# A change to a kernel

A Trainium2 kernel in raw Bass. Each change is traced through the code before it is run; then its result is given, and at the end why.

## The inputs

From the reference program:

~~~python
kernel_name = 'mk_xattn_ffn_d1_seqx_r4_0d354f'
~~~

The reference program's inputs, by name, type and shape:

~~~text
x: float32 [4, 512, 256]
ctx_1024: float32 [4, 512, 256]
mask_Bx1x1xS2_ff0: float32 [4, 1, 1, 512]
L0_xattn_W_Q: float32 [16, 256, 64]
L0_xattn_W_K: float32 [16, 256, 64]
L0_xattn_W_V: float32 [16, 256, 64]
L0_xattn_W_O: float32 [16, 64, 256]
L0_xattn_b_Q: float32 [16, 64]
L0_xattn_b_K: float32 [16, 64]
L0_xattn_b_V: float32 [16, 64]
L0_xattn_b_O: float32 [256]
L0_ffn_shared_w1: float32 [512, 256]
L0_ffn_shared_w2: float32 [256, 512]
L0_ffn_expert_w1: float32 [8, 512, 256]
L0_ffn_expert_w2: float32 [8, 256, 512]
L0_ffn_router_w: float32 [8, 256]
L0_ffn_ln_gamma: float32 [256]
L0_ffn_ln_beta: float32 [256]
~~~

## The kernel

This version passes the check below. Parts that the changes do not touch are left out, as marked.

~~~python
from contextlib import ExitStack
import concourse.bass as bass
from concourse import mybir
F32 = mybir.dt.float32
F32R = mybir.dt.float32r
U32 = mybir.dt.uint32
I32 = mybir.dt.int32
ALU = mybir.AluOpType
ACT = mybir.ActivationFunctionType
AX = mybir.AxisListType
P = 128
B, S, D = 4, 512, 256
T = B * S
NT = T // P
# ... lines 15 to 20 left out
NE = 8
# ... lines 22 to 44 left out
def attention_seen_keys(nc, x, ctx_t, mask, wkqv, bkq_d, ident_d, zt, xh, xl, lowest, future):
    ctx = ExitStack()
    with ctx:
        def sb(name, shape, dt=F32):
            return ctx.enter_context(nc.sbuf_tensor(name, shape, dt))
        def sem(name):
            return ctx.enter_context(nc.semaphore(name))
# ... lines 52 to 85 left out
        s_const = sem("s_const")
        s_xin = [sem(f"s_xin{b}") for b in range(B)]
        s_mask, s_fut, s_low, s_tile = sem("s_mask"), sem("s_fut"), sem("s_low"), sem("s_tile")
        s_cin = [sem(f"s_cin{k}") for k in range(2)]
        s_zero, s_gp, s_tab, passed = sem("s_zero"), sem("s_gp"), sem("s_tab"), sem("passed")
        s_bn, s_agg, s_ve, s_rstd, s_xn = (sem(n) for n in ("s_bn", "s_agg", "s_ve", "s_rstd", "s_xn"))
        s_xt, s_xh, s_xl, s_chi, s_clo = (sem(n) for n in ("s_xt", "s_xh", "s_xl", "s_chi", "s_clo"))
        s_wkq, s_wv, s_skq, s_sv = (sem(n) for n in ("s_wkq", "s_wv", "s_skq", "s_sv"))
        s_proj, s_hi, s_lo = sem("s_proj"), sem("s_hi"), sem("s_lo")
        s_sc, s_dg, s_max, s_nm, s_exp, s_rc, s_nrm = (sem(n) for n in ("s_sc", "s_dg", "s_max", "s_nm", "s_exp", "s_rc", "s_nrm"))
        s_t, s_ph, s_pl, s_z, s_zc, s_za = (sem(n) for n in ("s_t", "s_ph", "s_pl", "s_z", "s_zc", "s_za"))
        s_zo = [sem("s_zo0"), sem("s_zo1")]
# ... lines 98 to 167 left out
        def _(pool):
# ... lines 169 to 212 left out
            for i in range(QT):
                pool.wait_ge(s_tile, i + 1)
                dg = madd[:, :, S_OFF[i] + P * i:S_OFF[i] + P * (i + 1)]
                pool.tensor_tensor(dg, dg, ignore[:].rearrange("p (o n) -> p o n", o=1).to_broadcast([P, B, P]), ALU.add).then_inc(s_tab, 1)
# ... lines 217 to 394 left out
        def _(dve):
# ... lines 396 to 399 left out
            def moments(b):
# ... lines 401 to 407 left out
                dve.tensor_scalar(var_eps[:, b % 2], mv[:, b % 2, :, 1], EPS, None, ALU.add).then_inc(s_ve, 1)
# ... lines 409 to 432 left out
            dve.tensor_scalar(future[:, :, 0:QT - 1], tilemax[:, :, 1:QT], IGNORE, W8, ALU.add, ALU.mult).then_inc(s_fut, 1)
            dve.wait_ge(s_tab, B)
            seen2 = seen[:].rearrange("p (a c) -> p a c", a=1).to_broadcast([P, 2, P])
            def low(turn, which, u, last_turn):
# ... lines 437 to 439 left out
                if which == K_:
                    dve.scalar_tensor_tensor(out=kl[:, u % 2, :], in0=src, scalar=bkq[:, K_:K_ + 1],
                                             in1=kh[:, u % 2, :].bitcast(F32), op0=ALU.add, op1=ALU.subtract).then_inc(s_lo, 1)
                elif which == Q_:
                    for s in range(2):
                        rows = slice(s * DH, (s + 1) * DH)
                        dve.scalar_tensor_tensor(out=ql[rows, u % 2, s, :], in0=src[rows, :], scalar=bkq[rows, Q_:Q_ + 1],
                                                 in1=qh[rows, u % 2, s, :].bitcast(F32), op0=ALU.add,
# ... lines 448 to 451 left out
            def hide_future(turn, n, part):
# ... lines 453 to 455 left out
                else:
                    dg = sps[:, 1:3, :].rearrange("p a c -> p (a c)")[:, 256:256 + 640 + P]
                    dg = bass.AP(dg.tensor, dg.offset, [list(dg.ap[0]), [640, 2], [1, P]])
                dve.tensor_tensor(dg, dg, seen2, ALU.mult).then_inc(s_dg, 1)
            def masked_max(turn, n):
# ... lines 461 to 463 left out
                for i in range(QT):
                    bank, col = SB_[i]
                    dve.tensor_tensor_reduce(out=sc[:, n % NSB, S_OFF[i]:S_OFF[i] + S_W[i]],
                                             in0=sps[:, bank, col:col + S_W[i]],
                                             in1=madd[:, u, S_OFF[i]:S_OFF[i] + S_W[i]],
                                             scale=1.0, scalar=-3.0e38, op0=ALU.add, op1=ALU.max,
# ... lines 470 to 485 left out
            def z_add(turn, n):
# ... lines 487 to 489 left out
                dve.tensor_tensor(zz[rows, u % 2, :], zps[DH:P, :], zz[rows, u % 2, :], ALU.add).then_inc(s_za, 1)
# ... lines 491 to 512 left out
def attention_all_keys(nc, ap, zt, xh, xl, lowest, future):
    ctx = ExitStack()
    with ctx:
        def sb(name, shape, dt=F32):
            return ctx.enter_context(nc.sbuf_tensor(name, shape, dt))
        def sem(name):
            return ctx.enter_context(nc.semaphore(name))
# ... lines 520 to 541 left out
        a_in, a_gp, a_near, a_count, a_again, passed = (sem(n) for n in (
            "a_in", "a_gp", "a_near", "a_count", "a_again", "a_passed"))
        a_ld, a_kqv, a_copy, a_vt, a_sc, a_vec, a_nm, a_exp, a_p, a_pt, a_ptc, a_z, a_out = (sem(n) for n in (
# ... lines 545 to 619 left out
        def _(dve):
            dve.memset(ones[:], 1.0).then_inc(a_near, 1)
            dve.scalar_tensor_tensor(out=near[:], in0=lowest[:], scalar=-W8 * FAR_BELOW, in1=future[:],
                                     op0=ALU.add, op1=ALU.is_lt).then_inc(a_near, 1)
            dve.wait_ge(a_near, 2)
            dve.tensor_reduce(nears[:], near[:].rearrange("p b i -> p (b i)"), AX.X, ALU.add).then_inc(a_near, 1)
# ... lines 626 to 631 left out
            def turn(hp, b, at):
# ... lines 633 to 640 left out
                link(dve.tensor_scalar(later[:], mask[:], IGNORE, W8, ALU.add, ALU.mult))
                dve.wait_ge(a_kqv, at(a_kqv, 1))
                for which in (0, 1):
                    dve.tensor_scalar(kqv[:, which, :], pps[:, which, :], bias[:, bass.ds(hp, 1), which], None, ALU.add).then_inc(a_copy, 1)
# ... lines 645 to 647 left out
                for g, (s, i) in enumerate(UNITS):
                    diag = slice(i * P, (i + 1) * P)
                    dve.wait_ge(a_sc, at(a_sc, g + 1))
                    if i:
                        link(dve.tensor_tensor(sc[:, 0:i * P], sps[:, 0:i * P], past[:, 0:i * P], ALU.add))
                    link(dve.tensor_tensor(sc[:, diag], sps[:, diag], seen[:], ALU.mult))
                    link(dve.tensor_tensor(sc[:, diag], sc[:, diag], ignore[:], ALU.add))
                    link(dve.tensor_tensor(sc[:, diag], sc[:, diag], past[:, diag], ALU.add))
# ... lines 656 to 668 left out
NB = NT + NE - 1
NA = NT + NB
NS = NT // 2
def feed_forward(nc, ap, zt, rows_in, rows_out, out):
    with ExitStack() as ctx:
        def sb(name, shape, dt=F32):
            return ctx.enter_context(nc.sbuf_tensor(name, shape, dt))
        keep = {
            "x2": sb("x2", [P, NT, D]),
            "h": sb("h", [P, NT, D]),
            "slot": sb("slot", [P, NT], U32),
            "prob": sb("prob", [P, NT]),
# ... lines 681 to 689 left out
        run_experts(nc, rows_in, rows_out, out, **keep)
def route(nc, ap, zt, rows_in, x2, h, slot, prob, expert, six, ident, t1, t2, s1, s2):
    ctx = ExitStack()
    with ctx:
        def sb(name, shape, dt=F32):
            return ctx.enter_context(nc.sbuf_tensor(name, shape, dt))
        def sem(name):
            return ctx.enter_context(nc.semaphore(name))
# ... lines 698 to 714 left out
        before = sb("before", [P, P])
# ... lines 716 to 719 left out
        hot = sb("hot", [P, NT, NE])
        count = sb("count", [P, 2, NT, NE])
        filled = sb("filled", [P, NE, NT])
        ends = sb("ends", [P, 2, NE])
        first = sb("first", [P, NE])
        pos = sb("pos", [P, NT, NE])
        fslot = sb("fslot", [P, NT])
        ended = sb("ended", [P, NB, NE])
        ends_before = sb("ends_before", [P, NB])
# ... lines 729 to 738 left out
        cps = last_ps[:, 256:512].rearrange("p (a t e) -> p a t e", a=2, t=NT)
        r_in, r_gp, r_x, r_bv, r_bo, passed, r_fill = (sem(n) for n in (
            "r_in", "r_gp", "r_x", "r_bv", "r_bo", "r_passed", "r_fill"))
        r_in2, r_x2 = sem("r_in2"), sem("r_x2")
        r_z = [sem("r_z0"), sem("r_z1")]
        r_w = [sem(f"r_w{k}") for k in range(3)]
        r_abs, r_add, r_sum, r_size, r_big, r_t, r_t2 = (sem(n) for n in (
            "r_abs", "r_add", "r_sum", "r_size", "r_big", "r_t", "r_t2"))
        r_o, r_res, r_dve, r_link, r_ve, r_pow, r_n2, r_hg, r_h, r_ht, r_hc, r_log, r_e, r_ez = (sem(n) for n in (
            "r_o", "r_res", "r_dve", "r_link", "r_ve", "r_pow", "r_n2", "r_hg", "r_h", "r_ht", "r_hc", "r_log", "r_e", "r_ez"))
        r_hot, r_cnt, r_tail, r_rows, r_hx = sem("r_hot"), sem("r_cnt"), sem("r_tail"), sem("r_rows"), sem("r_hx")
# ... lines 750 to 767 left out
        def _(sp):
# ... lines 769 to 779 left out
            sp.dma_start(x2[:, 0:QT], xv[:, 0:QT]).then_inc(r_x, 16)
# ... lines 781 to 783 left out
            sp.dma_start(x2[:, QT:], xv[:, QT:]).then_inc(r_x2, 16)
            turns(sp, turn)
            sp.wait_ge(r_gp, 1)
            sp.dma_start(rows_in[NS * P:(NS + NB) * P].rearrange("(n p) d -> p n d", p=P),
                         zero[:].rearrange("p (o d) -> p o d", o=1).to_broadcast([P, NB, D])).then_inc(r_fill, 16)
            sp.wait_ge(r_fill, 16)
        @block.gpsimd
        def _(pool):
# ... lines 792 to 807 left out
            def scale_shift(b):
# ... lines 809 to 813 left out
                pool.tensor_tensor(hx[:], hb, rows[:, 2:3, :].to_broadcast([P, QT, D]), ALU.add).then_inc(r_h, 1)
            def size_sums(b, k):
# ... lines 816 to 819 left out
                pool.tensor_tensor(wsum[:, k, 0:F], a1[:, 0], a1[:, 1], ALU.add).then_inc(r_add, 1)
                pool.tensor_tensor(wsum[:, k, F:], a2[:, 0], a2[:, 1], ALU.add).then_inc(r_add, 1)
                for j in range(2, FT):
                    wait_alone(pool, r_add, at(b, r_add, 4 * k + j), passed)
                    pool.tensor_tensor(wsum[:, k, F:], wsum[:, k, F:], a2[:, j], ALU.add).then_inc(r_add, 1)
            def less(b, k):
                wait_alone(pool, r_big, at(b, r_big, 4 * k + 4), passed)
                e = bass.ds(b * WK + k, 1)
# ... lines 828 to 906 left out
        def _(act):
# ... lines 908 to 911 left out
            def router_in(b, loop_half=False):
# ... lines 913 to 917 left out
                at_row = b * S if loop_half else (NB * P + b * S)
                act.dma_start(rows_in[bass.ds(at_row, S)].rearrange("(t p) d -> p t d", p=P),
# ... lines 920 to 938 left out
        def _(dve):
# ... lines 940 to 942 left out
            dve.tensor_tensor(rows[:, 0, :], rows[:, 0, :], wps[:, 1, 0:D], ALU.add).then_inc(r_bv, 1)
            def tile(v, b, t):
                return v[:, bass.ds(b * QT + t, 1), :].rearrange("p o d -> p (o d)")
            def residual(b, t):
                dve.wait_ge(r_o, at(b, r_o, t + 1))
                dve.tensor_tensor(tile(x2, b, t), ops[:, bank(t), 0:D], tile(x2, b, t), ALU.add).then_inc(r_res, 1)
            def norms(b):
                wait_alone(dve, r_res, at(b, r_res, QT), passed)
                for t in range(QT):
                    dve.bn_stats(stats[:, t, :], tile(x2, b, t)).then_inc(r_dve, 1)
# ... lines 953 to 956 left out
                dve.tensor_scalar(ve[:], mv[:, :, 1], 1.0 + EPS, EPS * EPS, ALU.mult, ALU.add).then_inc(r_ve, 1)
                dve.wait_ge(r_pow, at(b, r_pow, 1))
                for t in range(QT):
                    last = dve.tensor_scalar(tile(h, b, t), tile(x2, b, t), mv[:, t, 0:1], rstd[:, t:t + 1], ALU.subtract, ALU.mult)
                last.then_inc(r_n2, 1)
            def weights(b, k):
                e = bass.ds(b * WK + k, 1)
# ... lines 964 to 977 left out
            def softmax(b):
# ... lines 979 to 993 left out
                link(dve.tensor_reduce(es, e, AX.X, ALU.add))
# ... lines 995 to 997 left out
                link(dve.scalar_tensor_tensor(out=cand, in0=below, scalar=float(NE), in1=iota, op0=ALU.mult, op1=ALU.add))
# ... lines 999 to 1002 left out
                weights(b, 0)
                residual(b + 1, 0)
                weights(b, 1)
                residual(b + 1, 1)
                residual(b + 1, 2)
                weights(b, 2)
                residual(b + 1, 3)
                norms(b + 1)
                softmax(b)
            dve.wait_ge(r_x, 16)
            for t in range(QT):
                residual(0, t)
            norms(0)
            dve.wait_ge(r_x2, 16)
            turns(dve, turn)
            softmax(B - 1)
            dve.wait_ge(r_cnt, 1)
            done = [0]
            def link(ins):
                done[0] += 1
                ins.then_inc(r_tail, 1)
                dve.wait_ge(r_tail, done[0])
            rank, total = cps[:, 0], cps[:, 1]
            link(dve.tensor_copy(count[:, 0], total))
            src, dst = 0, 1
            for k in (1, 2, 4, 8):
                link(dve.tensor_copy(count[:, dst, 0:k], count[:, src, 0:k]))
                link(dve.tensor_tensor(count[:, dst, k:], count[:, src, k:], count[:, src, 0:NT - k], ALU.add))
                src, dst = dst, src
            counts = count[:, src, NT - 1, :]
            link(dve.scalar_tensor_tensor(out=filled[:], in0=numbers[:, 0:NT].rearrange("p (o n) -> p o n", o=1).to_broadcast([P, NE, NT]),
                                          scalar=float(P), in1=counts.rearrange("p (n o) -> p n o", o=1).to_broadcast([P, NE, NT]),
                                          op0=ALU.mult, op1=ALU.is_lt))
            link(dve.tensor_reduce(first[:], filled[:], AX.X, ALU.add))
            link(dve.tensor_copy(ends[:, 0], first[:]))
            a, z = 0, 1
            for k in (1, 2, 4):
                link(dve.tensor_copy(ends[:, z, 0:k], ends[:, a, 0:k]))
                link(dve.tensor_tensor(ends[:, z, k:], ends[:, a, k:], ends[:, a, 0:NE - k], ALU.add))
                a, z = z, a
            end = ends[:, a].rearrange("p (o n) -> p o n", o=1)
            link(dve.tensor_tensor(first[:], ends[:, a], first[:], ALU.subtract))
            link(dve.tensor_tensor(pos[:], count[:, src], total, ALU.subtract))
            link(dve.tensor_tensor(pos[:], pos[:], rank, ALU.add))
            link(dve.scalar_tensor_tensor(out=pos[:], in0=first[:].rearrange("p (o n) -> p o n", o=1).to_broadcast([P, NT, NE]),
                                          scalar=float(P), in1=pos[:], op0=ALU.mult, op1=ALU.add))
            link(dve.tensor_tensor(pos[:], pos[:], hot[:], ALU.mult))
            link(dve.tensor_reduce(fslot[:], pos[:], AX.X, ALU.add))
            link(dve.tensor_scalar(slot[:], fslot[:], float(NS * P), None, ALU.add))
            link(dve.tensor_tensor(ended[:], numbers[:, 0:NB].rearrange("p (n o) -> p n o", o=1).to_broadcast([P, NB, NE]),
                                   end.to_broadcast([P, NB, NE]), ALU.is_ge))
            link(dve.tensor_reduce(ends_before[:], ended[:], AX.X, ALU.add))
            link(dve.tensor_scalar(fexp[:], numbers[:], 0.0, None, ALU.mult))
            link(dve.tensor_scalar(fexp[:, NS:NS + NB], ends_before[:], 1.0, float(NE), ALU.add, ALU.min))
            link(dve.tensor_copy(expert[:], fexp[:]))
            link(dve.scalar_tensor_tensor(out=two[:], in0=fexp[:, 1:], scalar=16.0, in1=fexp[:, 0:NA - 1], op0=ALU.mult, op1=ALU.add))
            link(dve.scalar_tensor_tensor(out=rest[:], in0=two[:, 4:], scalar=256.0, in1=two[:, 2:NA - 3], op0=ALU.mult, op1=ALU.add))
            link(dve.scalar_tensor_tensor(out=six[:], in0=rest[:], scalar=256.0, in1=two[:, 0:NA - 5], op0=ALU.mult, op1=ALU.add))
            assert done[0] == TAIL, done[0]
TAIL = 33
def run_experts(nc, rows_in, rows_out, out, x2, h, slot, prob, expert, six, ident, t1, t2, s1, s2):
    ctx = ExitStack()
    with ctx:
        def sb(name, shape, dt=F32):
            return ctx.enter_context(nc.sbuf_tensor(name, shape, dt))
        def ps(name):
            return ctx.enter_context(nc.psum_tensor(name, [P, 2, 512], F32))
        def sem(name):
            return ctx.enter_context(nc.semaphore(name))
        hb = sb("hb", [P, 2, D])
        hh, hl = sb("hh", [P, 2, KT, P], F32R), sb("hl", [P, 2, KT, P], F32R)
        zf = sb("zf", [P, 2, F])
        gf = sb("gf", [P, 2, F])
        gh, gl = sb("gh", [P, 2, FT, P], F32R), sb("gl", [P, 2, FT, P], F32R)
        yb = sb("yb", [P, 2, D])
        ysh = sb("ysh", [P, NT, D])
        yrt = sb("yrt", [P, NT, D])
        hps, fps, gps, yps = ps("hps3"), ps("fps"), ps("gps"), ps("yps")
        f_ld = [sem("f_ld0"), sem("f_ld1")]
        f_st = [sem("f_st0"), sem("f_st1")]
# ... lines 1083 to 1089 stand in the diff
        BODY = (NA - 2 - LEAD.stop) // UN
        assert LEAD.stop + UN * BODY == NA - 2
        def after(eng, s, n):
            j, m = n
            if not isinstance(j, int) or UN * j + m >= 0:
                eng.wait_ge(s, j * UN + (m + 1))
        def after_dma(eng, s, n):
            j, m = n
            if not isinstance(j, int) or UN * j + m >= 0:
                eng.wait_ge(s[m % 2], j * (16 * UN // 2) + 16 * (m // 2 + 1))
        def there(n):
            j, m = n
            return not isinstance(j, int) or 0 <= UN * j + m < NA
        def number(n):
            return n[0] * UN + n[1]
        def schedule(eng, step, with_experts=False):
            def one(n):
                return eng.value_load(expert[0:1, bass.ds(number(n), 1)], min_val=0, max_val=NE)
            def at(m):
                return (lambda k: (0, m + k),) + ((one,) if with_experts else ())
            for m in LEAD:
                step(*at(m))
            with eng.Fori(0, BODY) as j:
                found = ()
                if with_experts:
                    w = eng.value_load(six[0:1, bass.ds(j * UN + LEAD.stop - 1, 1)], min_val=0, max_val=NE * 0x111111)
                    found = (lambda n: ((w >> 4 * (n[1] - LEAD.stop + 1)) & 15).with_bounds(min_val=0, max_val=NE),)
                for m in range(LEAD.stop, LEAD.stop + UN):
                    step(lambda k, m=m: (j, m + k), *found)
            for m in (NA - 2, NA - 1, NA):
                step(*at(m))
# ... lines 1121 to 1129 stand in the diff
                    store(n)
                n = i(4)
                if there(n):
                    if isinstance(n[0], int) and n[1] == NS:
                        sp.wait_ge(f_sct, 16 * NT)
                    after(sp, f_ht, i(2))
                    sp.dma_start(hb[:, n[1] % 2], rows_in.rearrange("(n p) d -> n p d", p=P)[number(n)]).then_inc(f_ld[n[1] % 2], 16)
            for m in LEAD:
                step(lambda k, m=m: (0, m + k))
# ... lines 1139 to 1168 stand in the diff
                n = i(2)
                if there(n):
                    k = n[1] % 2
                    after_dma(pe, f_ld, n)
                    after(pe, f_hl, i(0))
                    for kt in range(KT):
                        last = pe.transpose(hps[:, k, kt * P:(kt + 1) * P], hb[:, k, kt * P:(kt + 1) * P], ident[:])
                    last.then_inc(f_ht, 1)
                n = i(1)
                if there(n):
                    k = n[1] % 2
                    e = block_expert(n)
                    after(pe, f_hl, n)
                    after(pe, f_z, i(-1))
                    parts = [(v, kt) for kt in range(KT) for v in (hh, hl)]
                    for v, kt in parts:
                        last = pe.matmul(fps[:, k, :], v[:, k, kt, :], t1[:, bass.ds(e, 1), kt, :].rearrange("p o n -> p (o n)"),
                                         start=((v, kt) == parts[0]), stop=((v, kt) == parts[-1]))
                    last.then_inc(f_f, 1)
                n = i(0)
                if there(n):
                    k = n[1] % 2
                    after(pe, f_silu, n)
                    after(pe, f_gl, i(-2))
                    for j in range(FT):
                        last = pe.transpose(gps[:, k, j * P:(j + 1) * P], gf[:, k, j * P:(j + 1) * P], ident[:])
                    last.then_inc(f_gt, 1)
                n = i(-1)
                if there(n):
                    k = n[1] % 2
                    e = block_expert(n)
                    after(pe, f_gl, n)
                    after(pe, f_yb, i(-3))
                    parts = [(v, j) for j in range(FT) for v in (gh, gl)]
                    for v, j in parts:
                        last = pe.matmul(yps[:, k, 0:D], v[:, k, j, :], t2[:, bass.ds(e, 1), j, :].rearrange("p o n -> p (o n)"),
                                         start=((v, j) == parts[0]), stop=((v, j) == parts[-1]))
                    last.then_inc(f_y, 1)
            schedule(pe, step, True)
        @block.scalar
        def _(act):
            def step(i):
                n = i(2)
                if there(n):
                    k = n[1] % 2
                    after(act, f_ht, n)
                    after(act, f_f, i(0))
                    act.activation(hh[:, k].rearrange("p t n -> p (t n)"), hps[:, k, 0:D], ACT.Copy).then_inc(f_hh, 1)
                n = i(0)
                if there(n):
                    k = n[1] % 2
                    after(act, f_gt, n)
                    after(act, f_y, i(-2))
                    act.activation(gh[:, k].rearrange("p t n -> p (t n)"), gps[:, k, :], ACT.Copy).then_inc(f_gh, 1)
                n = i(1)
                if there(n):
                    k = n[1] % 2
                    after(act, f_z, n)
                    after(act, f_gt, i(-1))
                    act.activation(gf[:, k], zf[:, k], ACT.Silu).then_inc(f_silu, 1)
            schedule(act, step)
        @block.vector
        def _(dve):
            def step(i, block_expert):
                n = i(2)
                if there(n):
                    k = n[1] % 2
                    after(dve, f_hh, n)
                    dve.tensor_tensor(hl[:, k].rearrange("p t n -> p (t n)"), hps[:, k, 0:D],
                                      hh[:, k].bitcast(F32).rearrange("p t n -> p (t n)"), ALU.subtract).then_inc(f_hl, 1)
                n = i(1)
                if there(n):
                    k = n[1] % 2
                    e = block_expert(n)
                    after(dve, f_f, n)
                    after(dve, f_silu, i(-1))
                    dve.tensor_tensor(zf[:, k], fps[:, k, :], s1[:, bass.ds(e, 1), :].rearrange("p o n -> p (o n)"), ALU.mult).then_inc(f_z, 1)
                n = i(0)
                if there(n):
                    k = n[1] % 2
                    after(dve, f_gh, n)
                    dve.tensor_tensor(gl[:, k].rearrange("p t n -> p (t n)"), gps[:, k, :],
                                      gh[:, k].bitcast(F32).rearrange("p t n -> p (t n)"), ALU.subtract).then_inc(f_gl, 1)
                n = i(-1)
                if there(n):
                    k = n[1] % 2
                    e = block_expert(n)
                    after(dve, f_y, n)
# ... lines 1257 to 1270 stand in the diff
    import numpy as _np
    import concourse.bacc as _bacc
    from concourse import mybir as _mybir
    from concourse.bass_utils import run_bass_kernel_spmd as _run
    a = {k: _np.asarray(v) for k, v in inputs.items()}
    c = _np.ascontiguousarray
    wkqv = _np.stack([a[f"L0_xattn_W_{n}"] for n in "KQV"])
    wkqv = wkqv.reshape(3, HP, 2, KT, P, DH).transpose(1, 4, 0, 3, 2, 5)
    bkq = _np.stack([a[f"L0_xattn_b_{n}"] for n in "KQ"]).reshape(2, HP, P).transpose(2, 1, 0)
    ffn = "L0_ffn_"
    w1 = _np.concatenate([a[ffn + "shared_w1"][None], a[ffn + "expert_w1"]]).reshape(NE + 1, F, KT, P).transpose(0, 3, 2, 1)
    w2 = _np.concatenate([a[ffn + "shared_w2"][None], a[ffn + "expert_w2"]]).reshape(NE + 1, D, FT, P).transpose(0, 3, 2, 1)
    arrays = {
        "x": c(a["x"].reshape(T, D)),
        "ctx_t": c(a["ctx_1024"].reshape(T, KT, P).transpose(2, 1, 0)),
        "mask": c(_np.broadcast_to(a["mask_Bx1x1xS2_ff0"].reshape(B, 1, S), (B, P, S))),
        "wkqv": c(wkqv.reshape(HP, P, 3, KT, P)),
        "bkq": c(bkq),
        "bv": c(a["L0_xattn_b_V"].reshape(HP, P).T),
        "ident": _np.eye(P, dtype=_np.float32),
        "wo": c(a["L0_xattn_W_O"].reshape(HP, P, D).transpose(1, 0, 2)),
        "rows": c(_np.broadcast_to(_np.stack([a["L0_xattn_b_O"], a[ffn + "ln_gamma"], a[ffn + "ln_beta"]]), (P, 3, D))),
        "w": c(_np.concatenate([w1.reshape(NE + 1, P, KT * F), w2.reshape(NE + 1, P, FT * D)], axis=2)),
        "wr": c(a[ffn + "router_w"].reshape(NE, KT, P).transpose(2, 1, 0)),
    }
    nc = _bacc.Bacc("TRN2", target_bir_lowering=False, num_devices=1)
    ap = {n: nc.dram_tensor(f"in_{n}", v.shape, _mybir.dt.from_np(v.dtype), kind="ExternalInput").ap() for n, v in arrays.items()}
    out = nc.dram_tensor("out", (T, D), _mybir.dt.float32, kind="ExternalOutput").ap()
    zt = nc.dram_tensor("zt", (HP, P, T), _mybir.dt.float32, kind="Internal").ap()
    attention(nc, ap, zt)
    rows_in, rows_out = (nc.dram_tensor(n, (NA * P, D), _mybir.dt.float32, kind="Internal").ap() for n in ("rows_in", "rows_out"))
    feed_forward(nc, ap, zt, rows_in, rows_out, out)
    r = _run(nc, [{f"in_{n}": v for n, v in arrays.items()}], core_ids=[0])
    return _np.asarray(r.results[0]["out"]).reshape(B, S, D)
~~~

## The check

Each version is built for the chip and then run in the instruction-level simulator with its race detector on. The run must end, and the outputs must be finite and agree with the reference within bounds. A version can fail by a data race, a semaphore race, a deadlock, NaN or inf, wrong values, a read of memory that it has not written, or a refusal by the build. The simulator fills memory that was never written with NaN and refuses most reads of bytes that still belong to an earlier tile.

## Change 1, to the kernel above

~~~diff
--- before.py
+++ after.py
@@ -1083,7 +1083,7 @@
         f_ht, f_hh, f_hl, f_f, f_z, f_silu, f_gt, f_gh, f_gl, f_y, f_yb, passed = (sem(n) for n in (
             "f_ht", "f_hh", "f_hl", "f_f", "f_z", "f_silu", "f_gt", "f_gh", "f_gl", "f_y", "f_yb", "f_passed"))
         f_sh = [sem(f"f_sh{k}") for k in range(NS + 1)]
-        f_rt, f_sct = sem("f_rt"), sem("f_sct")
+        f_rt, f_sct = [sem("f_rt0"), sem("f_rt1")], sem("f_sct")
         f_mid, f_sum, f_out = sem("f_mid"), sem("f_sum"), sem("f_out")
         UN = 4
         LEAD = range(-4, NS - 3)
@@ -1121,9 +1121,14 @@
         block = ctx.enter_context(nc.Block())
         @block.sync
         def _(sp):
+            sh = rows_out.rearrange("(t p) d -> p t d", p=P)
             def store(n):
                 after(sp, f_yb, n)
                 sp.dma_start(rows_out.rearrange("(n p) d -> n p d", p=P)[number(n)], yb[:, n[1] % 2]).then_inc(f_st[n[1] % 2], 16)
+            def fetch_first_half():
+                for n in (NS - 2, NS - 1):
+                    sp.wait_ge(f_st[n % 2], 16 * (n // 2 + 1))
+                sp.dma_start(ysh[:, 0:NS], sh[:, 0:NS]).then_inc(f_sh[0], 16)
             def step(i):
                 n = i(-2)
                 if there(n):
@@ -1139,30 +1144,27 @@
             with sp.Fori(0, BODY - 1) as j:
                 for m in range(LEAD.stop, LEAD.stop + UN):
                     step(lambda k, m=m: (j, m + k))
+            fetch_first_half()
             for m in range(LEAD.stop + UN * (BODY - 1), NA + 2):
                 step(lambda k, m=m: (0, m + k))
-            sh = rows_out.rearrange("(t p) d -> p t d", p=P)
-            for n in (NS - 2, NS - 1):
-                sp.wait_ge(f_st[n % 2], 16 * (n // 2 + 1))
-            sp.dma_start(ysh[:, 0:NS], sh[:, 0:NS]).then_inc(f_sh[0], 16)
             for t in range(NS, NT):
                 n = NB + t
                 sp.wait_ge(f_st[n % 2], 16 * (n // 2 + 1))
                 sp.dma_start(ysh[:, t], sh[:, n]).then_inc(f_sh[t - NS + 1], 16)
-            for t in range(NT):
-                sp.wait_ge(f_sum, t + 1)
-                sp.dma_start(out.rearrange("(t p) d -> t p d", p=P)[t], x2[:, t, :]).then_inc(f_out, 16)
-            sp.wait_ge(f_out, 16 * NT)
+            for t in range(0, NT, 4):
+                sp.wait_ge(f_sum, t + 4)
+                sp.dma_start(out.rearrange("(t p) d -> p t d", p=P)[:, t:t + 4], x2[:, t:t + 4, :]).then_inc(f_out, 16)
+            sp.wait_ge(f_out, 16 * NT // 4)
         @block.gpsimd
         def _(pool):
             for t in range(NT):
                 pool.indirect_dma_start(rows_in, bass.IndirectOffsetOnAxis(ap=slot[:, t:t + 1], axis=0), h[:, t, :], None).then_inc(f_sct, 16)
+            pool.wait_ge(f_sh[0], 16)
+            pool.tensor_tensor(x2[:, 0:NS], x2[:, 0:NS], ysh[:, 0:NS], ALU.add).then_inc(f_mid, 1)
             for n in (NS + NB - 2, NS + NB - 1):
                 pool.wait_ge(f_st[n % 2], 16 * (n // 2 + 1))
             for t in range(NT):
-                pool.indirect_dma_start(yrt[:, t, :], None, rows_out[0:(NS + NB) * P], bass.IndirectOffsetOnAxis(ap=slot[:, t:t + 1], axis=0)).then_inc(f_rt, 16)
-            pool.wait_ge(f_sh[0], 16)
-            pool.tensor_tensor(x2[:, 0:NS], x2[:, 0:NS], ysh[:, 0:NS], ALU.add).then_inc(f_mid, 1)
+                pool.indirect_dma_start(yrt[:, t, :], None, rows_out[0:(NS + NB) * P], bass.IndirectOffsetOnAxis(ap=slot[:, t:t + 1], axis=0)).then_inc(f_rt[t // NS], 16)
         @block.tensor
         def _(pe):
             def step(i, block_expert):
@@ -1257,14 +1259,13 @@
                     after_dma(dve, f_st, i(-3))
                     dve.tensor_tensor(yb[:, k], yps[:, k, 0:D], s2[:, bass.ds(e, 1), :].rearrange("p o n -> p (o n)"), ALU.mult).then_inc(f_yb, 1)
             schedule(dve, step, True)
-            dve.wait_ge(f_rt, 16 * NT)
+            for t in range(NS, NT):
+                dve.wait_ge(f_sh[t - NS + 1], 16)
+                dve.tensor_tensor(x2[:, t, :], x2[:, t, :], ysh[:, t], ALU.add).then_inc(f_mid, 1)
+            dve.wait_ge(f_mid, 1 + NS)
             for t in range(NT):
-                if t < NS:
-                    dve.wait_ge(f_mid, 1)
-                else:
-                    dve.wait_ge(f_sh[t - NS + 1], 16)
-                    dve.tensor_tensor(x2[:, t, :], x2[:, t, :], ysh[:, t], ALU.add).then_inc(f_mid, 1)
-                    dve.wait_ge(f_mid, t - NS + 2)
+                if t % NS == 0:
+                    dve.wait_ge(f_rt[t // NS], 16 * NS)
                 dve.scalar_tensor_tensor(out=x2[:, t, :], in0=yrt[:, t], scalar=prob[:, t:t + 1], in1=x2[:, t, :],
                                          op0=ALU.mult, op1=ALU.add).then_inc(f_sum, 1)
 def kernel(**inputs):
~~~

### Trace

1. The diff, hunk by hunk.
- Semaphores: `f_rt` becomes the pair `f_rt0`, `f_rt1`; `f_sct` stays single.
- Sync, top: `sh` is defined earlier, and the waits plus the DMA into `ysh[:, 0:NS]` move into `fetch_first_half`.
- Sync, middle and end: `fetch_first_half()` runs between the `Fori` and the trailing steps. The output goes out in four DMAs of four tiles, on `f_sum` and `f_out`.
- Pool: the `f_sh[0]` wait and the add into `x2[:, 0:NS]` move ahead of the `f_st` waits and the gathers. Gathers increment `f_rt[t // NS]`.
- Vector: the eight second-half adds come first, then one wait `1 + NS` on `f_mid`, then the final multiply-adds with a wait on `f_rt` at each half.

2. Constants. T = 2048, so NT = 16, NE = 8, NB = 23, NA = 39, NS = 8. `LEAD` is -4..4, `LEAD.stop` is 5, and BODY = (37 - 5) / 4 = 8. Sync's `Fori(0, BODY - 1)` makes 7 trips, m from 5 to 32. The trailing range is 33..40. Blocks 0..7 are the first shared half, 8..30 the expert blocks and 31..38 the second shared half.

3. Does the moved fetch read rows that are already stored? A step stores n = m - 2, so after m = 32 stores 0..30 have been issued. The waits for n = 6 and 7 are `f_st[0] >= 16 * 4 = 64` and `f_st[1] >= 64`. Can a later store's partial increments supply the 64, the hazard the Trainium skill's DMA page describes for two DMAs in flight on one semaphore?
- Store n needs `after(sp, f_yb, n)`.
- The `yb` write for block n runs after `after_dma(dve, f_st, i(-3))`, whose block is n - 2 because the write uses `i(-1)`. That has the same parity.
- So store 8 cannot be issued before store 6's full count, and one store per semaphore is in flight. The value 64 means stores 0, 2, 4 and 6 have landed; odd blocks go the same way.

4. Is anything still in flight that overlaps the fetch? Stores 29 and 30 may be. They write blocks 29 and 30 of `rows_out`, while `sh[:, 0:NS]` covers rows 0..1023. Later stores write 31..38. All are disjoint. `ysh[:, 0:NS]` has no earlier reader or writer in the block, and later fetches write `ysh[:, t]` for t = 8..15. The destination [128, 8, 256] matches the source.

5. Can the early fetch or the early pool wait close a cycle?
- Sync waits at `f_st >= 64`, values reached long before m = 32: store 30 needs `f_yb` 30, which needs store 28. It does not stall on anything later.
- Pool first issues all 16 scatters on `f_sct`, and only then waits for `f_sh[0]`. Sync's `sp.wait_ge(f_sct, 16 * NT)` is met at m = 4, n = 8, in `LEAD`, and depends only on those scatters.
- No engine's `schedule` waits on `f_mid`, `f_rt` or `f_sum`. Vector takes them up after `schedule` ends.
- Pool's following waits are for n = 29 and 30: `f_st[1] >= 240` and `f_st[0] >= 256`. Those stores come from the loop and need no pool work after the scatters.
No cycle is found.

6. The early pool add. It reads `x2[:, 0:8]` and `ysh[:, 0:8]`, and writes `x2[:, 0:8]`. `f_sh[0]` takes one DMA, so 16 is its full count. While the experts run, no printed step of sync, PE, scalar or vector touches `x2`. Vector's second-half adds touch `x2[:, 8:16]`, disjoint. Both operands are SBUF, which GpSimd may access. The shared port with vector costs time by the Trainium skill's SBUF page, not correctness. The next pool instructions are waits and gathers, which read `slot` and write `yrt`; neither is an operand of the add.

7. The gathers. They read `rows_out[0:31 * 128]`. Blocks 8..30 have landed by the waits of step 5 together with the same-parity chain of step 3. Stores 31..38 may run beside them, outside that range. t = 0..7 increment `f_rt[0]` eight times, 128 in all; t = 8..15 do so on `f_rt[1]`. Vector waits at t = 0 and t = 8 for `16 * NS = 128`, the complete total of each. Several gathers share a semaphore, but only the total is waited for, so partial completions cannot pass early.

8. `f_mid`. Increments: one from pool, eight from vector, total 9. The wait is `1 + NS = 9`, all of them. The unordered mix from two engines cannot pass before every add has finished. This replaces the removed intermediate waits `f_mid >= 1` and `f_mid >= t - NS + 2`: each multiply-add reads an `x2` tile finished before 9 was reached. The vector page warns that same-engine read-after-write needs a semaphore; the wait on 9 gives it. Among the eight adds, tiles differ, so no hazard lies between neighbours.

9. `f_sh` indices in the vector loop: `t - NS + 1` runs 1..8, and `f_sh` has NS + 1 = 9 members. Sync issues those fetches for n = 31..38 on the same indices, each after its `f_st` wait: n = 31 needs `f_st[1] >= 256`, n = 38 needs `f_st[0] >= 320`. The even stores number 20, so 320 is reachable; the odd ones number 19, and n = 37 needs 304.

10. The output. For t = 0, 4, 8, 12 the waits are `f_sum >= 4, 8, 12, 16`. Only vector increments `f_sum`, one per tile in order, and the PSUM page calls its queue strict FIFO, so value 4 means tiles 0..3. The DMA reads `x2[:, t:t + 4, :]`, [128, 4, 256], and writes the view `p t d` with the same shape and row mapping t * 128 + p. While it reads, vector writes only higher tiles. `f_out` gets 4 * 16 = 64, and `16 * NT // 4` = 64. Each output row is written once.

11. Names and leftovers. Could a use of the old single `f_rt` remain? Its two uses, the gather and the vector wait, are both indexed. `sh` and `fetch_first_half` are defined before their calls. One semaphore is added, to about thirty in this function, against the 256 on the core, of which some are reserved. No SBUF or PSUM tensor grows. All DMAs are waited for by some engine before the block ends: stores 37 and 38 by sync, gathers by vector, outputs by sync.

12. Weighing. No step left a fault. The riskiest new access is the pool's write of `x2[:, 0:NS]` during the expert phase with vector's later read; `dve.wait_ge(f_mid, 1 + NS)` closes it, and `pool.wait_ge(f_sh[0], 16)` closes its input. The early fetch is closed by the `f_st` waits and the same-parity chain. The forecast is a pass.

Verdict before the run: it passes the check (chance of passing: 92 in 100).

### Result

The version passed the check.

## Why change 1 passed

A near version deadlocked:

~~~text
DeadlockException: Deadlock detected!
simulate(): machine quiescent with 6 timeline(s) still parked — deadlock:
  The program has branches, so an instruction said to be still to come may never run.
  Core 0: PL is stuck at I-4911 (TensorTensor, kernel.py:1164): f_sh0 (Sem222) is 0 and must be >= 16. Nothing found on this core adds to it.
  Core 0: DVE is stuck at I-6369 (EventSemaphore, just before kernel.py:1271): f_rt (Sem231) is 0 and must be >= 256. PL I-4916 (DMACopy, kernel.py:1168) would add 16, but comes 3 instructions after I-4911, where PL is stuck; 15 more instructions would add to it.
[cut]
~~~

From that version to this one (the hunks that bear on the fault; 4 others are left out):

~~~diff
--- before.py
+++ after.py
@@ -1136,6 +1136,4 @@
                 n = i(4)
                 if there(n):
-                    if isinstance(n[0], int) and n[1] == NS + UN * BODY - 1:
-                        fetch_first_half()
                     if isinstance(n[0], int) and n[1] == NS:
                         sp.wait_ge(f_sct, 16 * NT)
@@ -1147,4 +1145,5 @@
                 for m in range(LEAD.stop, LEAD.stop + UN):
                     step(lambda k, m=m: (j, m + k))
+            fetch_first_half()
             for m in range(LEAD.stop + UN * (BODY - 1), NA + 2):
                 step(lambda k, m=m: (0, m + k))
~~~

The easiest place to break was the moved fetch of `ysh[:, 0:NS]`. The Pool add now stands before the gathers and waits on `f_sh[0]`, so a missing fetch would stop Pool and everything behind it. What holds is the bare call `fetch_first_half()` between the `Fori` and the trailing steps: it is emitted once, under no condition.

The near version called it inside a step, under `if there(n):` and `n[1] == NS + UN * BODY - 1`. With NS = 8, UN = 4 and BODY = 8 that number is 39, and `there` demands a number below NA = 39. In the `Fori`, `n[0]` is no int. The call was therefore never emitted.

Its message fits: `f_sh0` "is 0 and must be >= 16. Nothing found on this core adds to it", with Pool stuck at the TensorTensor I-4911. Vector's wait on `f_rt` for 256 is the consequence, since the sixteen gathers of 16 each come behind that add.

The rule comes from the code and the message: a wait needs an emitted increment. The rest holds too. The waits of 64 cover blocks 6 and 7, `after_dma(dve, f_st, i(-3))` keeps one store per semaphore in flight, and `dve.wait_ge(f_mid, 1 + NS)` needs all nine adds.

The trace in hindsight. The forecast was right. Steps 3 and 5 decided it: the fetch is issued after the loop, its waits of 64 are reached early, and no earlier work needs Pool's later instructions. Step 8's count of 9 and step 7's totals of 128 per half recount correctly, as do 240, 256, 304, 320 and 64 for the output. The pass settles, for the simulator, the doubts about a cycle through Pool and about the early fetch beside stores 29 and 30; it says nothing about the chip. Step 5 did not spell out that the call is unconditional, though step 1 placed it between loop and trailing steps.

To carry over. When a DMA that feeds a semaphore is moved into a software-pipelined schedule, evaluate its guarding conditions with the real constants and confirm that it is emitted and runs as many times as the wait counts before trusting a wait on it. Then check that its own waits do not depend on work behind that wait.
